# A change to a kernel

A Trainium2 kernel in raw Bass. Each change is traced through the code before it is run; then its result is given, and at the end why.

## The inputs

From the reference program:

~~~python
kernel_name = 'mk_conv_attn_hybrid_d2_conv_nhwc512_r4_d98976'
~~~

The reference program's inputs, by name, type and shape:

~~~text
x: float32 [16, 32, 32, 128]
L0_conv_qkv_w: float32 [384, 128]
L0_conv_q_bias: float32 [128]
L0_conv_v_bias: float32 [128]
L0_conv_logit_scale: float32 [16, 1, 1]
L0_conv_cpb_w1: float32 [128, 2]
L0_conv_cpb_b1: float32 [128]
L0_conv_cpb_w2: float32 [16, 128]
L0_conv_proj_w: float32 [128, 128]
L0_conv_proj_b: float32 [128]
L0_conv_norm1_g: float32 [128]
L0_conv_norm1_b: float32 [128]
L0_conv_fc1_w: float32 [512, 128]
L0_conv_fc1_b: float32 [512]
L0_conv_fc2_w: float32 [128, 512]
L0_conv_fc2_b: float32 [128]
L0_conv_norm2_g: float32 [128]
L0_conv_norm2_b: float32 [128]
L1_attn_Wqkv: float32 [128, 384]
L1_attn_Wout: float32 [128, 128]
L1_attn_bout: float32 [128]
L1_attn_conv_w: float32 [33, 1, 2, 16]
L1_ffn_gate_w: float32 [8, 128]
L1_ffn_gate_b: float32 [8]
L1_ffn_sw1: float32 [2, 512, 128]
L1_ffn_sb1: float32 [2, 512]
L1_ffn_sw2: float32 [2, 128, 512]
L1_ffn_sb2: float32 [2, 128]
L1_ffn_rw1: float32 [8, 512, 128]
L1_ffn_rb1: float32 [8, 512]
L1_ffn_rw2: float32 [8, 128, 512]
L1_ffn_rb2: float32 [8, 128]
~~~

## The kernel

This version passes the check below. Parts that the changes do not touch are left out, as marked.

~~~python
from contextlib import ExitStack
import math
import numpy as np
import concourse.bass as bass
from concourse import mybir
F32 = mybir.dt.float32
F16 = mybir.dt.float16
ALU = mybir.AluOpType
ACT = mybir.ActivationFunctionType
X = mybir.AxisListType.X
C = 128
P = 128
HW = 32
WS, SS = 8, 4
N = WS * WS
T = HW * HW
NP = T // P
NH, HD = 16, 8
AH, AD = 8, 16
LM = 64
SEG = T // LM
F = 512
NE = 8
NX = 10
FC = F // P
# ... lines 26 to 28 left out
TG = 512
NR = 2 * 16 * T // TG + NE - 1
RJ = 33
class Signal:
    def __init__(self, sem, per, by=1):
        self.sem, self.per, self.by = sem, per, by
    def at(self, turn, n):
        return turn * (self.per * self.by) + n * self.by
# ... lines 37 to 66 left out
def build(nc, NB, A, out):
    _, _, _, KY, KX = window_constants()
    with ExitStack() as ctx:
        def sb(name, shape, dt=F32):
            return ctx.enter_context(nc.sbuf_tensor(name, shape, dt))
        phase_sems = []
        def sem(name):
            phase_sems.append(nc.alloc_semaphore(name))
            return phase_sems[-1]
# ... lines 76 to 79 left out
        def signal(name, per, by=1):
            return Signal(sem(name), per, by)
# ... lines 82 to 84 left out
        psum = ctx.enter_context(nc.psum_tensor("psum", [P, 8 * 512], F32))
        def apart(eng):
            eng.sem_inc(s_apart, 1)
        def banks(i, n):
            return psum[:, 512 * i:512 * (i + n)]
        def bank(i):
            return banks(i, 1)
        ident = sb("ident", [P, P])
# ... lines 93 to 99 left out
        wvc = sb("wvc", [P, C])
        wout = sb("wout", [P, C])
        gw = sb("gw", [P, NE])
        gb = sb("gb", [P, NE])
        headmask = sb("headmask", [P, AH])
        nhalf = sb("nhalf", [P, NP])
        ones1 = sb("ones1", [1, P])
        tri16 = sb("tri16", [P, P], F16)
        ones16 = sb("ones16", [P, P], F16)
# ... lines 109 to 117 left out
        def phase_setup(c1, W):
            with ExitStack() as c2:
                def sb(name, shape, dt=F32):
                    return c2.enter_context(nc.sbuf_tensor(name, shape, dt))
# ... lines 122 to 273 left out
        def phase_attention(c1, W):
            I32 = mybir.dt.int32
            BF16 = mybir.dt.bfloat16
            def sb(name, shape, dt=F32):
                return c1.enter_context(nc.sbuf_tensor(name, shape, dt))
# ... lines 279 to 288 left out
            mT = sb("mT", [P, 2, P], F16)
            pT = sb("pT", [P, 2, 4, 2, 2 * N])
            rs = sb("rs", [P, NH])
            on = sb("on", [P, 2, C])
            onT = sb("onT", [P, 2, P])
# ... lines 294 to 298 left out
            beside = psum[:, 0:4 * 512].rearrange("q (j c) -> q j c", j=4)
            heads, turned = beside[:, :, 0:256], beside[:, :, 256:512]
            maxima = bank(7)[:, 256:320].bitcast(F16)
# ... lines 302 to 320 left out
                def real(self):
                    return not isinstance(self.b, int) or 0 <= self.b < NB
# ... lines 323 to 328 left out
            def met(eng, s, q, n=1):
                if q.real():
                    eng.wait_ge(s.sem, (s.per * s.by) * NP * q.b + s.by * (s.per * q.p + n))
# ... lines 332 to 362 left out
            with nc.Block() as block:
# ... lines 364 to 540 left out
                def _(pe):
                    high = lambda a: a.bitcast(BF16).rearrange("p (n two) -> p n two", two=2)[:, :, 1]
                    def rows(j):
                        return slice(32 * j, 32 * j + 32)
# ... lines 545 to 659 left out
        def phase_mlp(W):
            TURNS = NB // 2
            assert NB % 2 == 0
            with ExitStack() as c1:
                def sb(name, shape, dt=F32):
                    return c1.enter_context(nc.sbuf_tensor(name, shape, dt))
# ... lines 666 to 676 left out
                tr_ps, hi_ok, lo_ok, ve_ok, rstd_ok, xb_ok = (
                    signal("f_" + k, 1) for k in "tr_ps hi_ok lo_ok ve_ok rstd_ok xb_ok".split())
                h_ps, gl_ok, o_ps, st_ok, mv_ok, g_ok, x_ok = (
                    signal("f_" + k, 4) for k in "h_ps gl_ok o_ps st_ok mv_ok g_ok x_ok".split())
                class Group:
# ... lines 682 to 684 left out
                    def real(self):
                        return not isinstance(self.g, int) or 0 <= self.g < TURNS
# ... lines 687 to 690 left out
                    def rows(self, dram):
                        return dram[self.g * 2 + self.k // 2].rearrange("(t p) c -> p t c", p=P)\
                            [:, 4 * (self.k % 2):4 * (self.k % 2) + 4, :]
                def met(eng, s, q, n=1):
                    if q.real():
                        eng.wait_ge(s.sem, (s.per * s.by * 4) * q.g + s.by * (s.per * q.k + n))
# ... lines 697 to 842 left out
        def phase_landmarks(lnT, klA, xA, xTA, yA, stR, stC):
            assert NB % 2 == 0
            TURNS = NB // 2
            with ExitStack() as c1:
                def sb(name, shape, dt=F32):
                    return c1.enter_context(nc.sbuf_tensor(name, shape, dt))
                t_in = sb("l_t", [P, NP, C])
# ... lines 850 to 852 left out
                lt = sb("l_lt", [P, T])
# ... lines 854 to 867 left out
                t_land = signal("l_t_land", 1, 16)
                st_ok, mv_ok, xn_ok = (signal("l_" + k, NP) for k in ("st_ok", "mv_ok", "xn_ok"))
                var_ok, rstd_ok, lnT_ok, kl_ps, s2_ps, d2_ok, e2_ok, m2_ok, x_ok, xT_ps, xT_ok, xkeep_ok = (
# ... lines 871 to 878 left out
                class Step:
# ... lines 880 to 883 left out
                    def real(self):
                        return not isinstance(self.g, int) or 0 <= self.g < TURNS
# ... lines 886 to 889 left out
                    def image(self):
                        return self.g * 2 + self.odd
                def met(eng, s, q, n=1):
                    if q.real():
                        eng.wait_ge(s.sem, (s.per * s.by * 8) * q.g + s.by * (s.per * q.k + n))
                def known(eng, s, q, n=1):
                    if q.real():
                        eng.wait_ge(s.sem, (s.per * s.by * 2) * q.g + s.by * (s.per * q.odd + n))
# ... lines 898 to 1133 left out
        def phase_pinv(xA, xTA, yA, zA, stR, stC):
            G = min(4, NB)
            with ExitStack() as c1:
                def sb(name, shape, dt=F32):
                    return c1.enter_context(nc.sbuf_tensor(name, shape, dt))
# ... lines 1139 to 1170 left out
                with nc.Block() as block:
# ... lines 1172 to 1252 left out
                    def _(pe):
# ... lines 1254 to 1259 left out
                        def group(g):
# ... lines 1261 to 1275 left out
                            for it in range(ITERS):
                                for k in range(3):
                                    for i in range(G):
                                        if it == 0 and k == 0:
                                            pe.wait_ge(a_ok.sem, a_ok.at(g, i + 1))
                                        pe.wait_ge(t_ok.sem, t_ok.at(g, G * (n - 1) + i + 1))
                                        apart(pe)
                                        if it == 0 and k == 2:
                                            pe.wait_ge(y_in.sem, y_in.at(g, i + 1))
# ... lines 1285 to 1292 left out
                            for i in range(G):
                                pe.wait_ge(a_ok.sem, a_ok.at(g, G * ITERS + i + 1))
                                pe.wait_ge(x_in.sem, x_in.at(g, i + 1))
                                apart(pe)
                                each(n, i, AD, lambda h, q: xs[half(q), i, LM * h:LM * h + LM],
# ... lines 1298 to 1303 stand in the diff
                def sb(name, shape, dt=F32):
                    return c1.enter_context(nc.sbuf_tensor(name, shape, dt))
                def two(name, shape):
# ... lines 1307 to 1318 stand in the diff
                onT = sb("m_onT", [P, 2, P])
                xn = sb("m_xn", [P, NP, C])
                rest = sb("m_rest", [P, NP, C])
                st = sb("m_st", [P, NP, 6])
                mv = sb("m_mv", [P, NP, 2])
                rstd = sb("m_rstd", [P, NP])
                xf = sb("m_xf", [P, T])
                xh = sb("m_xh", [P, T], F16)
                lg = sb("m_lg", [P, NP, NE])
                lm = sb("m_lm", [P, NP])
                gt = sb("m_gt", [P, NP, NE, NE])
# ... lines 1330 to 1337 stand in the diff
                mk16 = sb("m_mk16", [P, NP, NE], F16)
                pb = sb("m_pb", [P, NP, NE])
                prod = sb("m_prod", [P, 2, NP, NE])
                wprod = sb("m_wprod", [P, 2, NP, NE])
                posf = sb("m_posf", [P, 2, NP])
# ... lines 1343 to 1360 stand in the diff
                gate = signal("m_gate", 15)
                pos_ps, run_ok, idx_ok, hi16_ok, xtok_ok = (
# ... lines 1363 to 1371 stand in the diff
                        self.t = self.k % NP
                        self.odd = self.k // NP
                        self.r = self.k % 2
                    def real(self):
                        return not isinstance(self.g, int) or 0 <= self.g < TURNS
# ... lines 1377 to 1380 left out
                    def image(self):
                        return self.g * 2 + self.odd
                def met(eng, s, q):
                    if q.real():
                        eng.wait_ge(s.sem, (s.by * 16) * q.g + s.by * (q.k + 1))
                def known(eng, s, q, n=1):
                    if q.real():
                        eng.wait_ge(s.sem, (s.per * s.by * 2) * q.g + s.by * (s.per * q.odd + n))
                def tiles(eng, body):
# ... lines 1390 to 1392 left out
                        for g in range(2, TURNS - 1):
                            for k in range(16):
                                body(Tile(g, k))
                    for k in range(16):
# ... lines 1397 to 1403 stand in the diff
                    def _(sp):
                        for dst, name in LOADS:
                            sp.dma_start(dst[:], A[name]).then_inc(m_load, 16)
                        def step(j):
                            x, w = j + NP, j - 2 * NP
# ... lines 1409 to 1420 stand in the diff
                        tiles(sp, step)
# ... lines 1422 to 1427 stand in the diff
                            n += 1
                        for k in range(2):
                            for half in range(2):
                                gp.wait_ge(zd_set, n)
                                gp.memset(zd[k][64 * half:64 * half + 64, :, half, AD:AD + 1], 1.0).then_inc(zd_set, 1)
# ... lines 1433 to 1442 stand in the diff
                                met(gp, w_ps, j - 2)
                                old = w - NP
                                if old.real():
                                    gp.wait_ge(sent[old.odd].sem, sent[old.odd].at(old.g + 1, 0))
                                    apart(gp)
                                for k in range(2):
                                    q = slice(64 * k, 64 * k + 64)
                                    if k:
                                        known(gp, zd_in, x, 1)
# ... lines 1452 to 1465 stand in the diff
                                if old.real():
                                    gp.wait_ge(sent[y.odd].sem, sent[y.odd].at(old.g + 1, 0))
                                apart(gp)
# ... lines 1469 to 1472 left out
                            if j.t == 5 and y.real():
                                known(gp, hi_ok, y, 2)
                                gp.tensor_copy(x16[:, y.image(), 0:T], xh[:]).then_inc(keep_ok.sem, 1)
# ... lines 1476 to 1487 left out
                        for k in range(2):
                            gp.wait_ge(sent[k].sem, sent[k].at(TURNS, 0))
                    @block.scalar
# ... lines 1491 to 1514 stand in the diff
                                ac.activation(lt[x.odd][:], lnT[:, x.image(), :], ACT.Copy).then_inc(lt_in.sem, 1)
                            if j.t == 2 and x.real():
                                for u in range(2):
                                    known(ac, qT_ps, x, u + 1)
                                    ac.activation(qT[x.odd][:, 512 * u:512 * u + 512], bank((1, 7)[u]), ACT.Copy)\
                                        .then_inc(qT_ok.sem, 1)
                            if j.t == 3 and y.real():
# ... lines 1522 to 1524 left out
                                for u in range(2):
                                    known(ac, xf_ps, y, u + 1)
                                    s = slice(512 * u, 512 * u + 512)
                                    ac.activation(xf[:, s], bank((1, 7)[u]), ACT.Copy).then_inc(xf_ok.sem, 1)
                                    ac.activation(xh[:, s], bank((1, 7)[u]), ACT.Copy).then_inc(hi_ok.sem, 1)
                            if j.t == 5 and y.real():
                                known(ac, gate, y, 3)
                                ac.activation(lg[:], lg[:], ACT.Exp).then_inc(ex_ok.sem, 1)
                        tiles(ac, step)
# ... lines 1534 to 1549 stand in the diff
                            o = bank(6)[:, 0:AH * (AD + 1)].rearrange("p (h d) -> p h d", h=AH)
                            ve.reciprocal(r1[:, q.r, :], o[:, :, AD]).then_inc(r_ok.sem, 1)
                            met(ve, r_ok, q)
                            ve.tensor_tensor(on[:, q.r, :].rearrange("p (h d) -> p h d", h=AH), o[:, :, 0:AD],
                                             r1[:, q.r, :].unsqueeze(2).to_broadcast([P, AH, AD]), ALU.mult)\
# ... lines 1555 to 1561 stand in the diff
                            ve.bn_stats(st[:, q.t, :], t2[q.odd][:, q.t, :]).then_inc(st_ok.sem, 1)
                        def gate_logits(y):
                            known(ve, lg_ps, y)
                            ve.tensor_tensor(lg[:], bank(1)[:, 0:NP * NE].rearrange("p (t e) -> p t e", e=NE),
                                             gb[:].unsqueeze(1).to_broadcast([P, NP, NE]), ALU.add).then_inc(gate.sem, 1)
                            known(ve, gate, y, 1)
                            ve.tensor_reduce(lm[:], lg[:], X, ALU.max).then_inc(gate.sem, 1)
                            known(ve, gate, y, 2)
                            ve.tensor_tensor(lg[:], lg[:], lm[:].unsqueeze(2).to_broadcast([P, NP, NE]), ALU.subtract)\
                                .then_inc(gate.sem, 1)
                        def gate_compare(y):
                            known(ve, ex_ok, y)
                            ve.tensor_reduce(lm[:], lg[:], X, ALU.add).then_inc(gate.sem, 1)
                            known(ve, gate, y, 4)
                            ve.reciprocal(lm[:], lm[:]).then_inc(gate.sem, 1)
                            known(ve, gate, y, 5)
# ... lines 1578 to 1590 stand in the diff
                                             tri[:].rearrange("p a b -> p (a b)").unsqueeze(1).to_broadcast([P, NP, NE * NE]),
                                             ALU.mult).then_inc(gate.sem, 1)
                            known(ve, gate, y, 9)
                            flat = lambda a: a[:].rearrange("p t a b -> p (t a b)")
                            ve.tensor_tensor(flat(gt), flat(gt), flat(eq), ALU.add).then_inc(gate.sem, 1)
                            known(ve, gate, y, 10)
                            ve.tensor_reduce(rank[:].rearrange("p t e -> p (t e)"), gt[:].rearrange("p t a b -> p (t a) b"),
                                             X, ALU.add).then_inc(gate.sem, 1)
                            known(ve, gate, y, 11)
                            known(ve, run_ok, y - NP)
                            for k in range(2):
                                ve.tensor_scalar(sel[:, k], rank[:], float(k), None, ALU.is_equal).then_inc(gate.sem, 1)
                            ve.tensor_scalar(mk16[:], rank[:], 2.0, None, ALU.is_lt).then_inc(gate.sem, 1)
                            known(ve, gate, y, 14)
                            known(ve, cwT_ps, y - NP)
                            ve.tensor_tensor(cwl[:], mk16[:], lg[:], ALU.mult).then_inc(gate.sem, 1)
# ... lines 1607 to 1612 left out
                        def positions(w):
# ... lines 1614 to 1616 left out
                            ve.tensor_reduce(red[:], mk16[:].rearrange("p t e -> p e t"), X, ALU.add).then_inc(pos.sem, 1)
                            known(ve, pos, w, 1)
                            ve.tensor_tensor(prod[:].rearrange("p k t e -> p k (t e)"),
                                             sel[:].rearrange("p k t e -> p k (t e)"),
                                             pb[:].rearrange("p t e -> p (t e)").unsqueeze(1).to_broadcast([P, 2, NP * NE]),
                                             ALU.mult).then_inc(pos.sem, 1)
                            known(ve, pos, w, 2)
                            ve.tensor_tensor(run16[:], run16[:], red[:], ALU.add).then_inc(run_ok.sem, 1)
                            known(ve, pos, w, 3)
                            ve.tensor_reduce(posf[:].rearrange("p k t -> p (k t)"), prod[:].rearrange("p k t e -> p (k t) e"),
                                             X, ALU.add).then_inc(pos.sem, 1)
                            old = w - 2 * NP
                            if old.real():
                                ve.wait_ge(sent[w.odd].sem, sent[w.odd].at(old.g + 1, 0))
                            known(ve, pos, w, 4)
                            ve.tensor_copy(idxl[w.odd][:], posf[:]).then_inc(idx_ok.sem, 1)
                            ve.tensor_copy(posA[:, w.image(), :], posf[:].rearrange("p k t -> p (k t)")).then_inc(pos.sem, 1)
# ... lines 1634 to 1640 stand in the diff
                                for u in range(2):
# ... lines 1642 to 1663 stand in the diff
                                known(ve, xtok_ok, y - NP)
                                for t in range(NP):
                                    ve.tensor_scalar(xn[:, t, :], t2[y.odd][:, t, :], mv[:, t, 0:1], rstd[:, t:t + 1],
                                                     ALU.subtract, ALU.mult).then_inc(xn_ok.sem, 1)
                            if j.t == 5 and y.real():
# ... lines 1669 to 1671 left out
                                ve.tensor_tensor(x16[:, y.image(), T:2 * T], xf[:], xh[:], ALU.subtract).then_inc(lo_ok.sem, 1)
                            if j.t == 6 and y.real():
                                gate_compare(y)
                            if j.t == 7 and y.real():
                                gate_choose(y)
                        tiles(ve, step)
# ... lines 1678 to 1701 stand in the diff
                                pe.transpose(bank(0)[:, 0:P], on[:, q.r, :], ident[:]).then_inc(onT_ps.sem, 1)
                            if j.t == 0 and w.real():
                                known(pe, gate, w, 15)
                                known(pe, hi_ok, w, 2)
# ... lines 1706 to 1708 left out
                                i.then_inc(cwT_ps.sem, 1)
                            def normed_first(u):
                                known(pe, qT_ok, x, u + 1)
                                known(pe, b_ok, w, 2)
                                for t in range(4 * u, 4 * u + 4):
                                    known(pe, xn_ok, y, t + 1)
                                    i = pe.transpose(bank((1, 7)[u])[:, (t % 4) * P:(t % 4 + 1) * P], xn[:, t, :], ident[:])
# ... lines 1716 to 1723 stand in the diff
                                else:
                                    pe.wait_ge(run_set, 1)
                                at = bank(6)[:, 256:256 + NP * NE]
                                pe.matmul(at, tri16[:], mk16[:].rearrange("p t e -> p (t e)"), start=True, stop=False,
                                          skip_group_check=True)
                                for d in range(1, NP):
                                    pe.matmul(at[:, d * NE:NP * NE], ones16[:], mk16[:, 0:NP - d].rearrange("p t e -> p (t e)"),
                                              start=False, stop=False, skip_group_check=True)
# ... lines 1732 to 1753 stand in the diff
                                    i = pe.matmul(bank((1, 7)[t // 4])[:, (t % 4) * C:(t % 4 + 1) * C], cwT[:, t * P:(t + 1) * P],
                                                  b2r[:], start=True, stop=True)
                                i.then_inc(b_ps.sem, 1)
                            if j.t == 2 and x.real():
# ... lines 1758 to 1772 left out
        def phase_experts(lnT, posA, wts):
            NRC = NR * FC
            NQ = 2 * NB
            NC = NRC + NQ * 2 * FC
            with ExitStack() as c1:
                def sb(name, shape, dt=F32):
                    return c1.enter_context(nc.sbuf_tensor(name, shape, dt))
# ... lines 1780 to 1810 left out
                h_ps, g_ok, hi_a, hi_v, lo_ok, y_ps = (sem("e_" + k) for k in "h_ps g_ok hi_a hi_v lo_ok y_ps".split())
# ... lines 1812 to 1831 left out
                with nc.Block() as block:
                    @block.sync
                    def _(sp):
# ... lines 1835 to 1839 left out
                        for e in range(NE):
                            at = sp.value_load(pad[0:1, e:e + 1], min_val=0, max_val=NE * RJ * TG)
# ... lines 1842 to 1891 left out
                    def _(ac):
                        ac.wait_ge(tab_ok, 2)
                        for c in range(NC):
                            e, f = place(c)
                            if routed(c) and f == 0:
                                own = ac.value_load(tab[0:1, 0, c // FC:c // FC + 1], min_val=0, max_val=NX - 1)
# ... lines 1898 to 1909 left out
                    def _(ve):
# ... lines 1911 to 1945 left out
                        def packed(e):
                            pos = posA[:].rearrange("p b i -> p (b i)")
# ... lines 1948 to 1978 left out
                        for c in range(NC):
# ... lines 1980 to 1996 left out
                            else:
                                q, at = (c - NRC) // (2 * FC), (c - NRC) % (2 * FC)
# ... lines 1999 to 2008 left out
                    def _(pe):
# ... lines 2010 to 2021 left out
                        own = {}
# ... lines 2023 to 2042 left out
                        def output(c):
# ... lines 2044 to 2054 left out
                            for t in range(4):
                                o = bank(4 + n % 2)[:, C * t:C * t + C]
                                g = slice(t * P, t * P + P)
                                pe.matmul(o, ghi[:, c % 4, g], w2hi[:, e, f, :], start=first and t == 0, stop=False,
                                          skip_group_check=True)
                                pe.matmul(o, ghi[:, c % 4, g], w2lo[:, e, f, :], start=False, stop=False,
                                          skip_group_check=True)
                                i = pe.matmul(o, glo[:, c % 4, g], w2hi[:, e, f, :], start=False, stop=True,
                                              skip_group_check=True)
# ... lines 2064 to 2079 left out
        klA = sb("klA", [P, NB, LM])
        zA = sb("zA", [P, NB, 4 * AD])
        with ExitStack() as c2:
            def sb2(name, shape):
                return c2.enter_context(nc.sbuf_tensor(name, shape, F32))
# ... lines 2085 to 2097 left out
def host_arrays(inp):
    rel, queries, keys, _, _ = window_constants()
    f = lambda a: np.ascontiguousarray(a)
    rows = lambda a, *s: f(np.broadcast_to(np.reshape(a, (1, *s)), (P, *s)))
    I = {k: np.asarray(v) for k, v in inp.items()}
# ... lines 2103 to 2107 left out
    hh, cc = np.meshgrid(np.arange(AH), np.arange(AD), indexing="ij")
    hh, cc = hh.reshape(-1), cc.reshape(-1)
    convT = kernel_w[hh[None, :] - hh[:, None] + 16, cc[None, :] % 2, cc[:, None]]
    convmask = (cc[None, :] // 2 == cc[:, None] // 2).astype(np.float32)
# ... lines 2112 to 2117 stand in the diff
    for k in range(2):
        e = p // 32 + 4 * k
        esel[p, k, e] = 1.0
        rid16[:, k] = e + 2
# ... lines 2122 to 2127 left out
    return {
        "x": f(I["x"]).reshape(-1, T, C),
        "ident": np.eye(P, dtype=np.float32), "ident16": np.eye(P, dtype=np.float16),
        "tri16": np.triu(np.ones((P, P), np.float16), 1), "ones16": np.ones((P, P), np.float16),
# ... lines 2132 to 2138 stand in the diff
        "wqkT": f(L0("qkv_w").T), "qb": rows(np.concatenate([L0("q_bias"), np.zeros_like(L0("q_bias"))]), 2 * C),
        "projT": f(L0("proj_w").T), "projb": rows(L0("proj_b"), C),
        "vbcol": f(np.broadcast_to(L0("v_bias")[:, None], (C, P))),
        "g1": rows(L0("norm1_g"), C), "be1": rows(L0("norm1_b"), C),
# ... lines 2143 to 2149 left out
def kernel(**inputs):
# ... lines 2151 to 2156 left out
    NB = arrays["in_x"].shape[0]
# ... lines 2158 to 2161 left out
~~~

## The check

Each version is built for the chip and then run in the instruction-level simulator with its race detector on. The run must end, and the outputs must be finite and agree with the reference within bounds. A version can fail by a data race, a semaphore race, a deadlock, NaN or inf, wrong values, a read of memory that it has not written, or a refusal by the build. The simulator fills memory that was never written with NaN and refuses most reads of bytes that still belong to an earlier tile.

## Change 1, to the kernel above

~~~diff
--- before.py
+++ after.py
@@ -1298,6 +1298,7 @@
                                      lambda h, q: ay[half(q), i, h, LM:LM + AD], stride=AD)
                         groups(pe, group)
         def phase_mix(lnT, klA, zA, posA, wts):
+            BF16 = mybir.dt.bfloat16
             assert NB % 2 == 0
             TURNS = NB // 2
             with ExitStack() as c1:
@@ -1307,12 +1308,18 @@
                     return [sb(f"{name}{k}", shape) for k in range(2)]
                 t_in = two("m_t", [P, NP, C])
                 lt = two("m_lt", [P, T])
-                klm = two("m_klm", [P, AH, LM])
+                kl2 = two("m_kl2", [P, 2, LM])
                 zd = two("m_zd", [P, 4, 2, AD + 1])
                 qT = two("m_qT", [P, T])
                 t2 = two("m_t2", [P, NP, C])
-                m1 = sb("m_m1", [P, 2, AH])
-                e1 = sb("m_e1", [P, 2, AH, LM])
+                mq = sb("m_mq", [P, 2, P], BF16)
+                mT = sb("m_mT", [P, 2, P], BF16)
+                minus = sb("m_minus", [P, P])
+                minus16 = sb("m_minus16", [P, P], BF16)
+                ident_b = sb("m_ident", [P, P], BF16)
+                hm2 = sb("m_hm2", [P, 2])
+                bo2 = sb("m_bo2", [64, C], F16)
+                bo16 = sb("m_bo16", [64, C], F16)
                 p1T = sb("m_p1T", [P, 2, 4, P])
                 r1 = sb("m_r1", [P, 2, AH])
                 on = sb("m_on", [P, 2, C])
@@ -1330,8 +1337,7 @@
                 eq = sb("m_eq", [P, NP, NE, NE])
                 tri = sb("m_tri", [P, NE, NE])
                 bout = sb("m_bout", [P, C])
-                b2r = sb("m_b2r", [NE, C])
-                b2s = sb("m_b2s", [P, 2, C])
+                b2r = sb("m_b2r", [NE + 2, C])
                 rank = sb("m_rank", [P, NP, NE])
                 cwl = sb("m_cwl", [P, NP, NE])
                 sel = sb("m_sel", [P, 2, NP, NE])
@@ -1343,18 +1349,19 @@
                 red = sb("m_red", [P, NE])
                 idxl = [sb(f"m_idxl{k}", [P, 2, NP], mybir.dt.int32) for k in range(2)]
                 xt16 = [sb(f"m_xt16{k}", [P, NP, 2, C], F16) for k in range(2)]
-                cwT = sb("m_cwT", [NE, T])
+                cwT = sb("m_cwT", [NE + 2, T])
                 x16 = lnT[:].bitcast(F16)
                 m_load = sem("m_load")
-                b2s_ok = sem("m_b2s_ok")
+                made = sem("m_made")
+                bo_ok = sem("m_bo_ok")
                 zd_set = sem("m_zd_set")
                 run_set = sem("m_run_set")
                 wp_ok = signal("m_wp_ok", 1)
-                t_land = signal("m_t_land", 1, 16)
+                t_land = [signal(f"m_t_land{k}", 1, 16) for k in range(2)]
                 stored = signal("m_stored", 1, 16)
-                lt_in, klm_ok, tb_ok, var_ok, rstd_ok, keep_ok, lo_ok, lg_ps, ex_ok, cwT_ps, b_ps, r_out = (
-                    signal("m_" + k, 1) for k in "lt_in klm_ok tb_ok var_ok rstd_ok keep_ok lo_ok lg_ps ex_ok cwT_ps b_ps "
-                                                 "r_out".split())
+                lt_in, klm_ok, var_ok, rstd_ok, keep_ok, lo_ok, lg_ps, ex_ok, cwT_ps, b_ps = (
+                    signal("m_" + k, 1) for k in "lt_in klm_ok var_ok rstd_ok keep_ok lo_ok lg_ps ex_ok cwT_ps "
+                                                 "b_ps".split())
                 zd_in, qT_ps, qT_ok, xf_ps, xf_ok, hi_ok, cwT_ok, b_ok = (
                     signal("m_" + k, 2) for k in "zd_in qT_ps qT_ok xf_ps xf_ok hi_ok cwT_ok b_ok".split())
                 mv_ok, xn_ok = signal("m_mv_ok", NP), signal("m_xn_ok", NP)
@@ -1363,9 +1370,13 @@
                     signal("m_" + k, 1) for k in "pos_ps run_ok idx_ok hi16_ok xtok_ok".split())
                 pos = signal("m_pos", 5)
                 sent = [signal(f"m_sent{k}", 2 * NP, 16) for k in range(2)]
-                s_ps, mx_ok, d_ok, e_ok, eT_ps, eT_ok, o_ps, r_ok, on_ok, onT_ps, onT_ok, w_ps, t2_ok, st_ok = (
-                    signal("m_" + k, 1) for k in "s_ps mx_ok d_ok e_ok eT_ps eT_ok o_ps r_ok on_ok onT_ps onT_ok w_ps t2_ok "
+                s_ps, mx_ok, mT_ps, mT_ok, t_ps, pr_ok, o_ps, r_ok, on_ok, onT_ps, onT_ok, w_ps, t2_ok, st_ok = (
+                    signal("m_" + k, 1) for k in "s_ps mx_ok mT_ps mT_ok t_ps pr_ok o_ps r_ok on_ok onT_ps onT_ok w_ps t2_ok "
                                                  "st_ok".split())
+                beside = psum[:, 2 * 512:6 * 512].rearrange("p (j c) -> p j c", j=4)
+                heads = [beside[:, :, P * k:P * k + P] for k in range(2)]
+                turned = beside[:, :, 2 * P:3 * P]
+                maxima = bank(6)[:, 384:448].bitcast(BF16)
                 class Tile:
                     def __init__(self, g, k):
                         self.g, self.k = (g + k // 16 if k // 16 or isinstance(g, int) else g), k % 16
@@ -1397,7 +1408,7 @@
                         body(Tile(TURNS - 1, k))
                     for k in range(2 * NP):
                         body(Tile(TURNS, k))
-                LOADS = ((tri, "tri"), (bout, "bout"), (b2r, "b2r"), (b2s, "b2s"), (tri16, "tri16"),
+                LOADS = ((tri, "tri"), (bout, "bout"), (b2r, "b2r"), (minus, "minus"), (tri16, "tri16"),
                          (ebase, "ebase"), (rconst, "rconst"), (rid16, "rid16"))
                 with nc.Block() as block:
                     @block.sync
@@ -1409,12 +1420,10 @@
                             if j.t == 1 and x.real():
                                 met(sp, t2_ok, j - 2)
                                 apart(sp)
-                                known(sp, tb_ok, x - NP)
-                                apart(sp)
                                 sp.dma_start(t_in[x.odd][:], mid[x.image()].rearrange("(t p) c -> p t c", p=P))\
-                                    .then_inc(t_land.sem, 16)
+                                    .then_inc(t_land[x.odd].sem, 16)
                             if j.t == 2 and w.real():
-                                known(sp, r_out, w)
+                                known(sp, b_ok, w, 2)
                                 apart(sp)
                                 sp.dma_start(res[w.image()].rearrange("(t p) c -> p t c", p=P), rest[:])\
                                     .then_inc(stored.sem, 16)
@@ -1422,6 +1431,9 @@
                         sp.wait_ge(stored.sem, stored.at(NB, 0))
                     @block.gpsimd
                     def _(gp):
+                        gp.memset(mq[:].rearrange("p r c -> p (r c)"), 0.0).then_inc(made, 1)
+                        gp.memset(cwT[:], 1.0).then_inc(made, 1)
+                        gp.memset(bo2[:], 0.0).then_inc(made, 1)
                         n = 0
                         for k in range(2):
                             gp.memset(zd[k][:], 0.0).then_inc(zd_set, 1)
@@ -1433,10 +1445,9 @@
                                 n += 1
                         gp.wait_ge(zd_set, n)
                         gp.wait_ge(m_load, 16 * len(LOADS))
-                        gp.wait_ge(b2s_ok, 1)
                         def step(j):
                             x, y, w = j + NP, j - NP, j - 2 * NP
-                            if j.t == 0 and y.real():
+                            if j.t == 1 and y.real():
                                 known(gp, var_ok, y)
                                 gp.tensor_tensor(rstd[:], rstd[:], nhalf[:, 0:NP], ALU.pow).then_inc(rstd_ok.sem, 1)
                             if j.t == 1 and x.real():
@@ -1452,14 +1463,6 @@
                                     gp.tensor_copy(zd[x.odd][q, :, k, 0:AD],
                                                    zA[q, x.image(), :].rearrange("p (h d) -> p h d", h=4)).then_inc(zd_in.sem, 1)
                                 known(gp, zd_in, x, 2)
-                            if j.t == 2 and w.real():
-                                known(gp, b_ok, w, 2)
-                                gp.tensor_tensor(rest[:], rest[:], b2s[:, 0, :].unsqueeze(1).to_broadcast([P, NP, C]), ALU.add)\
-                                    .then_inc(r_out.sem, 1)
-                            if j.t == 3 and x.real():
-                                known(gp, t_land, x)
-                                gp.tensor_tensor(t_in[x.odd][:], t_in[x.odd][:], bout[:].unsqueeze(1).to_broadcast([P, NP, C]),
-                                                 ALU.add).then_inc(tb_ok.sem, 1)
                             if j.t == 3 and y.real():
                                 known(gp, xn_ok, y, NP)
                                 old = y - 2 * NP
@@ -1491,24 +1494,25 @@
                     def _(ac):
                         def step(j):
                             x, y, w = j + NP, j - NP, j - 2 * NP
-                            if j.real():
-                                met(ac, eT_ps, j)
-                                met(ac, o_ps, j - 2)
-                                ac.activation(p1T[:, j.r].rearrange("p a c -> p (a c)"), bank(4 + j.r), ACT.Copy)\
-                                    .then_inc(eT_ok.sem, 1)
-                            q = j - 1
+                            q = j - 2
                             if q.real():
                                 met(ac, onT_ps, q)
                                 met(ac, w_ps, q - 2)
                                 ac.activation(onT[:, q.r, :], bank(0)[:, 0:P], ACT.Copy).then_inc(onT_ok.sem, 1)
+                            if j.real():
+                                met(ac, t_ps, j)
+                                met(ac, o_ps, j - 2)
+                                ac.activation(p1T[:, j.r], turned, ACT.Exp).then_inc(pr_ok.sem, 1)
                             q = j + 1
                             if q.real():
-                                met(ac, d_ok, q)
-                                ac.activation(e1[:, q.r], e1[:, q.r], ACT.Exp).then_inc(e_ok.sem, 1)
+                                met(ac, mT_ps, q)
+                                met(ac, t_ps, q - 2)
+                                ac.activation(mT[:, q.r, :], maxima, ACT.Copy).then_inc(mT_ok.sem, 1)
                             if j.t == 0 and w.real():
                                 known(ac, cwT_ps, w)
+                                ac.wait_ge(made, 2)
                                 for u in range(2):
-                                    ac.activation(cwT[:, 512 * u:512 * u + 512], bank((1, 7)[u])[0:NE, :], ACT.Copy)\
+                                    ac.activation(cwT[0:NE, 512 * u:512 * u + 512], bank((1, 7)[u])[0:NE, :], ACT.Copy)\
                                         .then_inc(cwT_ok.sem, 1)
                             if j.t == 1 and x.real():
                                 met(ac, w_ps, j - 2)
@@ -1534,16 +1538,21 @@
                     @block.vector
                     def _(ve):
                         ve.wait_ge(m_load, 16 * len(LOADS))
-                        ve.tensor_tensor(b2s[:, 0, :], b2s[:, 0, :], b2s[:, 1, :], ALU.add).then_inc(b2s_ok, 1)
+                        ve.tensor_copy(ident_b[:], ident[:]).then_inc(bo_ok, 1)
+                        ve.tensor_copy(minus16[:], minus[:]).then_inc(bo_ok, 1)
+                        ve.tensor_reduce(hm2[:], headmask[:].rearrange("p (j g) -> p g j", g=2), X, ALU.add).then_inc(bo_ok, 1)
+                        ve.tensor_copy(bo16[:], bout[0:64, :]).then_inc(bo_ok, 1)
+                        ve.wait_ge(made, 3)
+                        ve.tensor_copy(bo2[0:1, :], bout[0:1, :]).then_inc(bo_ok, 1)
+                        ve.wait_ge(bo_ok, 4)
+                        ve.tensor_tensor(bo2[32:33, :], bout[32:33, :], bo16[32:33, :], ALU.subtract).then_inc(bo_ok, 1)
+                        ve.wait_ge(bo_ok, 6)
                         ve.memset(run16[:], 0.0).then_inc(run_set, 1)
-                        def soft(q):
+                        def top(q):
                             met(ve, s_ps, q)
-                            met(ve, eT_ps, q - 2)
-                            s = bank(2 + q.r).rearrange("p (h l) -> p h l", h=AH)
-                            ve.tensor_reduce(m1[:, q.r, :], s, X, ALU.max).then_inc(mx_ok.sem, 1)
-                            met(ve, mx_ok, q)
-                            ve.tensor_tensor(e1[:, q.r], s, m1[:, q.r, :].unsqueeze(2).to_broadcast([P, AH, LM]),
-                                             ALU.subtract).then_inc(d_ok.sem, 1)
+                            met(ve, mT_ps, q - 2)
+                            ve.tensor_reduce(mq[:, q.r, :].rearrange("p (j c) -> p j c", j=4)[:, :, 0:2],
+                                             heads[q.r].rearrange("p j (g l) -> p j g l", g=2), X, ALU.max).then_inc(mx_ok.sem, 1)
                         def normed(q):
                             met(ve, o_ps, q)
                             met(ve, onT_ps, q - 2)
@@ -1555,7 +1564,7 @@
                                 .then_inc(on_ok.sem, 1)
                         def add_out(q):
                             met(ve, w_ps, q)
-                            known(ve, tb_ok, q)
+                            ve.wait_ge(t_land[q.odd].sem, t_land[q.odd].at(q.g, 1))
                             ve.tensor_tensor(t2[q.odd][:, q.t, :], bank(0)[:, C:2 * C], t_in[q.odd][:, q.t, :], ALU.add)\
                                 .then_inc(t2_ok.sem, 1)
                             met(ve, t2_ok, q)
@@ -1578,13 +1587,10 @@
                             ve.tensor_tensor(lg[:], lg[:], lm[:].unsqueeze(2).to_broadcast([P, NP, NE]), ALU.mult)\
                                 .then_inc(gate.sem, 1)
                             known(ve, gate, y, 6)
-                            for t in range(NP):
-                                other = lg[:, t, :].unsqueeze(1).to_broadcast([P, NE, NE])
-                                own = lg[:, t, :].unsqueeze(2).to_broadcast([P, NE, NE])
-                                i1 = ve.tensor_tensor(eq[:, t], other, own, ALU.is_equal)
-                                i2 = ve.tensor_tensor(gt[:, t], other, own, ALU.is_gt)
-                            i1.then_inc(gate.sem, 1)
-                            i2.then_inc(gate.sem, 1)
+                            other = lg[:].unsqueeze(2).to_broadcast([P, NP, NE, NE])
+                            own = lg[:].unsqueeze(3).to_broadcast([P, NP, NE, NE])
+                            ve.tensor_tensor(eq[:], other, own, ALU.is_equal).then_inc(gate.sem, 1)
+                            ve.tensor_tensor(gt[:], other, own, ALU.is_gt).then_inc(gate.sem, 1)
                         def gate_choose(y):
                             known(ve, gate, y, 8)
                             ve.tensor_tensor(eq[:].rearrange("p t a b -> p t (a b)"), eq[:].rearrange("p t a b -> p t (a b)"),
@@ -1634,7 +1640,7 @@
                         def step(j):
                             x, y, w = j + NP, j - NP, j - 2 * NP
                             if (j + 1).real():
-                                soft(j + 1)
+                                top(j + 1)
                             if j.t == 1 and w.real():
                                 known(ve, b_ps, w)
                                 known(ve, stored, w - NP)
@@ -1642,22 +1648,22 @@
                                     ve.tensor_tensor(rest[:, 4 * u:4 * u + 4, :].rearrange("p t c -> p (t c)"), bank((1, 7)[u]),
                                                      t2[w.odd][:, 4 * u:4 * u + 4, :].rearrange("p t c -> p (t c)"), ALU.add)\
                                         .then_inc(b_ok.sem, 1)
-                            if j.real():
-                                normed(j)
+                            if (j - 1).real():
+                                normed(j - 1)
+                            if (j - 2).real():
+                                add_out(j - 2)
                             if j.t == 1 and w.real():
                                 positions(w)
-                            if (j - 1).real():
-                                add_out(j - 1)
-                            if j.t == 0 and y.real():
+                            if j.t == 1 and y.real():
                                 for t in range(NP):
-                                    met(ve, st_ok, y + t)
+                                    met(ve, st_ok, y + (t - 1))
                                     apart(ve)
                                     ve.bn_aggr(mv[:, t, :], st[:, t, :]).then_inc(mv_ok.sem, 1)
                                 known(ve, mv_ok, y, NP)
                                 ve.tensor_scalar(rstd[:], mv[:, :, 1], 1e-5, None, ALU.add).then_inc(var_ok.sem, 1)
                             if j.t == 2 and x.real():
-                                ve.tensor_tensor(klm[x.odd][:], klA[:, x.image(), :].unsqueeze(1).to_broadcast([P, AH, LM]),
-                                                 headmask[:].unsqueeze(2).to_broadcast([P, AH, LM]), ALU.mult)\
+                                ve.tensor_tensor(kl2[x.odd][:], klA[:, x.image(), :].unsqueeze(1).to_broadcast([P, 2, LM]),
+                                                 hm2[:].unsqueeze(2).to_broadcast([P, 2, LM]), ALU.mult)\
                                     .then_inc(klm_ok.sem, 1)
                             if j.t == 2 and y.real():
                                 known(ve, rstd_ok, y)
@@ -1678,24 +1684,37 @@
                     @block.tensor
                     def _(pe):
                         pe.wait_ge(m_load, 16 * len(LOADS))
+                        pe.wait_ge(bo_ok, 6)
+                        pe.wait_ge(made, 3)
+                        high = lambda a: a.bitcast(BF16).rearrange("p (n two) -> p n two", two=2)[:, :, 1]
+                        def rows(j):
+                            return slice(32 * j, 32 * j + 32)
                         def step(j):
                             x, y, w = j + NP, j - NP, j - 2 * NP
-                            if j.real():
-                                met(pe, e_ok, j)
-                                met(pe, eT_ok, j - 2)
-                                for h in range(4):
-                                    i = pe.transpose(bank(4 + j.r)[:, h * P:(h + 1) * P],
-                                                     e1[:, j.r, 2 * h:2 * h + 2, :].rearrange("p a l -> p (a l)"), ident[:])
-                                i.then_inc(eT_ps.sem, 1)
-                            q = j + 2
+                            if j.t == 2 and w.real():
+                                known(pe, pos, w, 1)
+                            q = j + 1
                             if q.real():
                                 known(pe, qT_ok, q, q.t // 4 + 1)
                                 known(pe, klm_ok, q)
-                                met(pe, d_ok, j)
-                                pe.matmul(bank(2 + q.r), qT[q.odd][:, q.t * P:(q.t + 1) * P],
-                                          klm[q.odd][:].rearrange("p h l -> p (h l)"), start=True, stop=True)\
-                                    .then_inc(s_ps.sem, 1)
+                                met(pe, pr_ok, q - 2)
+                                met(pe, mx_ok, q - 1)
+                                for r in range(4):
+                                    i = pe.matmul(heads[q.r][:, r, :], high(qT[q.odd][rows(r), q.t * P:(q.t + 1) * P]),
+                                                  high(kl2[q.odd][rows(r)].rearrange("p g l -> p (g l)")), start=True, stop=True)
+                                i.then_inc(s_ps.sem, 1)
                             q = j - 1
+                            if q.real():
+                                met(pe, pr_ok, q)
+                                known(pe, zd_in, q, 2)
+                                met(pe, on_ok, q - 1)
+                                met(pe, mT_ok, q + 1)
+                                for h in range(4):
+                                    n = 2 * (AD + 1)
+                                    i = pe.matmul(bank(6)[:, n * h:n * h + n], p1T[:, q.r, h, :],
+                                                  zd[q.odd][:, h].rearrange("p a d -> p (a d)"), start=True, stop=True)
+                                i.then_inc(o_ps.sem, 1)
+                            q = j - 2
                             if q.real():
                                 met(pe, on_ok, q)
                                 met(pe, t2_ok, q - 1)
@@ -1716,8 +1735,35 @@
                                 i.then_inc(xf_ps.sem, 1)
                             if j.t == 3 and y.real():
                                 normed_first(0)
+                            if j.real():
+                                met(pe, mx_ok, j + 1)
+                                met(pe, pr_ok, j - 1)
+                                met(pe, mT_ok, j)
+                                for r in range(4):
+                                    pe.matmul(turned[:, r, :], minus16[rows(r), :], mT[rows(r), j.r, :], start=True, stop=False,
+                                              skip_group_check=True)
+                                for r in range(4):
+                                    i = pe.matmul(turned[:, r, :], kl2[j.odd][rows(r)].rearrange("p g l -> p (g l)"),
+                                                  qT[j.odd][rows(r), j.t * P:(j.t + 1) * P], start=False, stop=True,
+                                                  skip_group_check=True)
+                                i.then_inc(t_ps.sem, 1)
+                            q = j - 2
+                            if q.real():
+                                met(pe, onT_ok, q)
+                                pe.matmul(bank(0)[:, C:2 * C], onT[:, q.r, :], wout[:], start=True, stop=False)
+                                pe.matmul(bank(0)[:, C:2 * C], lt[q.odd][:, q.t * P:(q.t + 1) * P], wvc[:], start=False,
+                                          stop=False)
+                                pe.matmul(bank(0)[:, C:2 * C], ones16[0:64, :], bo2[:], start=False, stop=True)\
+                                    .then_inc(w_ps.sem, 1)
+                            q = j + 1
+                            if q.real():
+                                met(pe, mx_ok, q)
+                                met(pe, mT_ok, q - 1)
+                                met(pe, on_ok, q - 2)
+                                pe.transpose(maxima, mq[:, q.r, :], ident_b[:]).then_inc(mT_ps.sem, 1)
                             if j.t == 1 and w.real():
                                 met(pe, on_ok, j - 1)
+                                met(pe, mT_ok, j + 1)
                                 known(pe, gate, w, 15)
                                 if (w - NP).real():
                                     known(pe, run_ok, w - NP)
@@ -1732,22 +1778,6 @@
                                 pe.matmul(at.rearrange("p (t e) -> p t e", e=NE), ones16[:],
                                           run16[:].unsqueeze(1).to_broadcast([P, NP, NE]), start=False, stop=True,
                                           skip_group_check=True).then_inc(pos_ps.sem, 1)
-                            if j.t == 2 and w.real():
-                                known(pe, pos, w, 1)
-                            if j.real():
-                                met(pe, eT_ok, j)
-                                known(pe, zd_in, j, 2)
-                                met(pe, on_ok, j - 1)
-                                for h in range(4):
-                                    n = 2 * (AD + 1)
-                                    i = pe.matmul(bank(6)[:, n * h:n * h + n], p1T[:, j.r, h, :],
-                                                  zd[j.odd][:, h].rearrange("p a d -> p (a d)"), start=True, stop=True)
-                                i.then_inc(o_ps.sem, 1)
-                            if q.real():
-                                met(pe, onT_ok, q)
-                                pe.matmul(bank(0)[:, C:2 * C], onT[:, q.r, :], wout[:], start=True, stop=False)
-                                pe.matmul(bank(0)[:, C:2 * C], lt[q.odd][:, q.t * P:(q.t + 1) * P], wvc[:], start=False,
-                                          stop=True).then_inc(w_ps.sem, 1)
                             if j.t == 0 and w.real():
                                 known(pe, cwT_ok, w, 2)
                                 for t in range(NP):
@@ -2112,6 +2142,7 @@
     headmask = np.zeros((P, AH), np.float32)
     headmask[np.arange(P), hh] = 0.25
     p = np.arange(P)
+    minus = -(p[:, None] % 32 == p[None, :] // LM).astype(np.float32)
     tile_of = p % 32
     esel = np.zeros((P, 2, NE), np.float32)
     rid16 = np.zeros((P, 4), np.float16)
@@ -2132,7 +2163,7 @@
         "ebase": rows(np.arange(NE, dtype=np.float32) * (RJ * TG), NE), "rconst": f(rconst), "rid16": rid16,
         "i64": i64, "tri": rows(np.tril(np.ones((NE, NE), np.float32), -1), NE, NE), "wqkv2": f(wqkv2), "wvT": f(wqkv2[:, 2 * C:].T), "wout": f(I["L1_attn_Wout"]),
         "bout": rows(I["L1_attn_bout"], C), "gw": f(I["L1_ffn_gate_w"].T), "gb": rows(I["L1_ffn_gate_b"], NE),
-        "b2r": f(I["L1_ffn_rb2"]), "b2s": rows(I["L1_ffn_sb2"], 2, C), "headmask": headmask,
+        "b2r": f(np.concatenate([I["L1_ffn_rb2"], I["L1_ffn_sb2"]])), "minus": minus, "headmask": headmask,
         "b1": f(bb.reshape(NX, FC, P).transpose(2, 0, 1)), "convT": f(convT), "convmask": convmask,
         "w1": f(w1.transpose(2, 0, 1)).reshape(P, NX * F),
         "w2": f(w2.reshape(NX, C, FC, P).transpose(3, 0, 2, 1)).reshape(P, NX * F),
~~~

### Trace

1. The hunks, in order.
 - `phase_mix` gains `BF16`. `klm`, `m1`, `e1` and `b2s` go. `kl2`, `mq`, `mT`, `minus`, `minus16`, `ident_b`, `hm2`, `bo2` and `bo16` come. `b2r` and `cwT` grow to NE+2 rows.
 - Semaphores: `made` and `bo_ok` are added, `t_land` becomes one per parity, and `tb_ok`, `r_out` and `b2s_ok` go. `mT_*`, `t_ps` and `pr_ok` replace `d_ok`, `e_ok` and `eT_*`.
 - PSUM: banks 2-5 hold `heads[0]`, `heads[1]` and `turned` (columns 0, 128, 256). `maxima` is bank 6, columns 384:448.
 - sync: waits for `t_in` and the store change. gpsimd: memsets are added, the rstd step moves to t==1, two adds go.
 - scalar: exp now reads `turned`; `mT` is copied; `onT` lags by two.
 - vector: setup copies, `top`, `normed(j-1)`, `add_out(j-2)`, the statistics at t==1, `kl2`, and one-instruction gate comparisons.
 - tensor: the step is reordered. host: `minus`, and `b2r` concatenated.

2. Space. Removed per partition: klm 4096, e1 4096, m1 64, b2s 1024. Added: kl2 1024, mq 512, mT 512, minus 512, minus16 256, ident_b 256, hm2 8, bo2 256, bo16 256. The total shrinks. The semaphore count is unchanged.

3. Algebra of the scores. `hm2[p,g]` sums headmask over h = 2j+g, giving 0.25 where the head parity is g. Partitions 32r..32r+31 hold heads 2r and 2r+1, so `heads[k][:, r, 64g+l]` is head 2r+g. `top` puts its maximum in `mq` column 32r+g. After the transpose that is row 32r+g of `mT`. `minus[p,m]` is -1 where p%32 == m//64, so row tile r subtracts row 32r+g from output rows 64g+l. This matches p1T's old layout (two heads of 64 landmarks), which `zd` expects. The unwritten columns of `mq` are zero from the memset, and vector waits `made` 3 before the first `top`. The maximum is only bf16-accurate, but it is the same number in numerator and denominator, so it cancels.

4. Biases. `bo2` row 0 is fp16(bout), row 32 is bout minus its fp16 value, and the other rows are zero. `ones16[0:64]` sums them into every token, which restores the bias dropped from `t_in`. `cwT` rows 8 and 9 stay 1.0 because scalar writes only `[0:NE]`, and `b2r` rows 8 and 9 are the two sb2 rows. The old `b2s` sum is reproduced. The setup reads `bo16` after `bo_ok` 4, the fourth increment on vector's own FIFO; the fifth comes from the instruction after it, so 4 cannot be reached without `bo16`.

5. Could `has_written` spoil `turned`? The start=True matmul clears the bits of bank 2+r. Its partner with start=False follows with no other write to that bank, since the four first matmuls go to banks 2, 3, 4 and 5. Row tile r always meets bank 2+r, so different row tiles never share a bank. In bank 6, the bf16 transpose clears bits as `first_mm` does, as the Trainium skill says under "PSUM — Partial Sum Buffer". It stands before the pos group, which is issued whole, and the O matmuls each start and stop alone. No partial sum is lost.

6. Banks 2-5 between engines. In step j, PE issues S(j+1) after `pr_ok(j-1)` and `mx_ok(j)`: both readers are gone. `top(j+1)` reads after `s_ps(j+1)`. T(j) waits `mx_ok(j+1)`, so vector has left. Exp(j) reads after `t_ps(j)`, and S(j+2) waits `pr_ok(j)`. At j=-1 the waits on unreal tiles vanish and only S(0), top(0), MT(0) and scalar's copy into `mT` run. At the last tile there is no S(j+1), and T waits `mT_ok(j)`, which implies `mx_ok(j)`.

7. Bank 6. O(j-1) waits `on_ok(j-2)` and `mT_ok(j)`. MT(j+1) waits `on_ok(j-1)`, so normed(j-1) has read. The pos group at t==1 waits `on_ok(j-1)` and `mT_ok(j+1)`. Does O at t==2 hit vector's read of pos? `known(pe, pos, w, 1)` now stands at the head of that step. The increment behind pos 1 is left out; the later waits 1 to 4 fit `pb` being first. Scalar's next `mT` read also comes after that wait.

8. Bank 0. onT(j-2) waits `t2_ok(j-3)`; W(j-3) had already waited `onT_ok(j-3)`. W(j-2) waits `onT_ok(j-2)`, and add_out(j-2) follows `w_ps`. Closed.

9. SBUF reuse. `mq` slot: `mT_ps(q-2)`. `mT` slot: `t_ps(q-2)`. `p1T`: `o_ps(j-2)`. `onT`: `w_ps(q-2)`. At t==2, `kl2[x.odd]` last served tile j-3; vector has passed `w_ps(j-2)`, which PE issues after T(j), and the Trainium skill ("TensorE: Matmul & The Clock Gate") has matmuls complete in program order. `qT[x.odd]` likewise: scalar has passed `t_ps(j)`. `lt` and `zd` at t==1 last served tile j-2, and both writers wait `w_ps(j-2)`. `t_in` waits `t2_ok(j-2)`, again the old image's last tile. `t_land[odd].at(g,1)` is 16(g+1), with one DMA per parity per turn.

10. The later statistics. At t==1 y.t is 1, so `y + (t-1)` covers the image's eight tiles, ending at j-2, which add_out has just issued. Tile j-1 overwrites `st` and `t2` only in step j+1, after `rest` read `t2` in step j. Tile's addition is left out; `j + 1` and `j - 2` suggest that an offset of -1 is ordinary.

11. Is there a cycle? For step j: S(j+1) and O(j-1) need only step j-1 work. top(j+1) needs S and `mT_ps(j-1)`. T(j) needs top. Scalar's first act, onT(j-2), needs PE's onT, already issued; W(j-2) follows. MT(j+1) needs normed(j-1), which needs O(j-1). At t==1, `rest` before normed needs `b_ps` from the end of step t==0, which needs scalar's cwT copies there. The pos group needs `mT_ok(j+1)` after MT. Vector's positions come after add_out(j-2), so nothing PE still needs sits behind it. gpsimd's rstd at t==1 waits var, and vector uses it at t==2. No cycle appears in the printed lines.

12. Legality. The S operands are both bf16 views; minus16 and mT both bf16; kl2 and qT both fp32; ones16 and bo2 both fp16. The transpose is bf16 into a bf16 view, 128 elements, even and word-aligned. The comparisons have three free dims (8,8,8), and the skill's Vector pages give `tensor_tensor` three 3-D patterns, with partitions counted apart; that fits. The reduction to bf16 is a maximum, not a sum. Gate counts remain 7 and 8.

13. Weighing. No fault is found. The riskiest access is PE writing `turned` in banks that vector reads as `heads`; `met(pe, mx_ok, j + 1)` closes it. The residual risk lies in the omitted lines and in builder rules for the mixed operands. The forecast is a pass.

Verdict before the run: it passes the check (chance of passing: 80 in 100).

### Result

The version passed the check. It also gave the right result on a Trainium2 chip.

## Why change 1 passed

A near version failed with a semaphore race:

~~~text
SemaphoreRace: DVE (I-38068) waits for semaphore $108 m_t_land >= 16, which can be met by SP (I-35366) (incremented it to 16) and also by SP (I-35368) (incremented it to 32): on hardware the wait may pass after either.
~~~

From that version to this one:

~~~diff
--- before.py
+++ after.py
@@ -1358,5 +1358,5 @@
                 run_set = sem("m_run_set")
                 wp_ok = signal("m_wp_ok", 1)
-                t_land = signal("m_t_land", 1, 16)
+                t_land = [signal(f"m_t_land{k}", 1, 16) for k in range(2)]
                 stored = signal("m_stored", 1, 16)
                 lt_in, klm_ok, var_ok, rstd_ok, keep_ok, lo_ok, lg_ps, ex_ok, cwT_ps, b_ps = (
@@ -1422,5 +1422,5 @@
                                 apart(sp)
                                 sp.dma_start(t_in[x.odd][:], mid[x.image()].rearrange("(t p) c -> p t c", p=P))\
-                                    .then_inc(t_land.sem, 16)
+                                    .then_inc(t_land[x.odd].sem, 16)
                             if j.t == 2 and w.real():
                                 known(sp, b_ok, w, 2)
@@ -1565,5 +1565,5 @@
                         def add_out(q):
                             met(ve, w_ps, q)
-                            known(ve, t_land, q)
+                            ve.wait_ge(t_land[q.odd].sem, t_land[q.odd].at(q.g, 1))
                             ve.tensor_tensor(t2[q.odd][:, q.t, :], bank(0)[:, C:2 * C], t_in[q.odd][:, q.t, :], ALU.add)\
                                 .then_inc(t2_ok.sem, 1)
@@ -1657,5 +1657,5 @@
                             if j.t == 1 and y.real():
                                 for t in range(NP):
-                                    met(ve, st_ok, y + t)
+                                    met(ve, st_ok, y + (t - 1))
                                     apart(ve)
                                     ve.bn_aggr(mv[:, t, :], st[:, t, :]).then_inc(mv_ok.sem, 1)
~~~

The easiest place to break was the token load. Before the change `known(sp, tb_ok, x - NP)` held image 1's DMA until gpsimd had added `bout` to image 0's landed tokens. That add is gone. `met(sp, t2_ok, j - 2)` names an unreal tile when image 1 is loaded, so the loads of images 0 and 1 can be in flight together.

In the near version both raised one `m_t_land`. The message says DVE's wait for 16 can be met by either SP increment, to 16 or to 32; these are the loads of images 0 and 1, the first two increments of that semaphore. Vector could then add tokens that had not landed.

Here `.then_inc(t_land[x.odd].sem, 16)` separates them, and `add_out` waits `t_land[q.odd].at(q.g, 1)`, which is 16(g+1). The next load on the same parity waits for `t2_ok` of that buffer's old last tile, whose `add_out` had passed the previous value. So one load per semaphore is outstanding. The Trainium skill's DMA page gives the rule: one semaphore per in-flight slot. The message reports a wait for 16 that either of two loads in flight on one semaphore can meet.

The near version also had `met(ve, st_ok, y + t)`. At t==1 it ends at tile j-1, whose `add_out` stands in vector's next step, so vector would wait on itself (read from the code; the message reports only the race). `y + (t - 1)` ends at j-2.

The trace in hindsight. The forecast was right. Step 9 held the deciding facts, `t_in` gated by `t2_ok(j-2)` and "one DMA per parity per turn", but treated them as buffer reuse; it never asked whether images 0 and 1 could both be in flight after `tb_ok` went. Step 10 closed the other near fault correctly, with the last awaited tile at j-2. Recounted: 9280 bytes per partition removed against 3592 added, and 28 semaphores among the changed names on both sides. Step 7's order of the `pos` increment and step 10's tile arithmetic rested on left-out lines. The pass, with the right result on a chip, settles the doubt on mixed operands in step 13.

To carry over. When a change removes a consumer whose semaphore also delayed the next DMA, check whether two loads can now be in flight on one completion semaphore. When work is delayed by a tile, recount the last tile that an in-order engine waits for.
